# Per-sequence expert matmul with identity, then a condition-selected 128x128 matmul

A Trainium2 kernel in raw Bass, and a series of changes to it. Each change is traced through the code, then its result is given.

The kernel sorts 128 steps, each one sequence and one 512-column chunk, into groups that share a chunk of one expert's weights. In the steps' matmuls every fp32 operand is split into a high and a low float32r part, and the tensor engine sums three products into a `z_ps` bank, then multiplies by the split `a_full` into `out_ps`. Sync and scalar queues load, the vector engine adds the identity and transposes, the scalar engine rounds and evicts, and gpsimd and the vector engine subtract to get the low parts. The first four steps run piece by piece as a ramp while weights arrive; most later steps run in loops, with the vector engine preparing the next group's weights in the other half of `w_high` and `w_low`. Counting semaphores, several of them started above zero, order every reuse of a buffer.

## The inputs

The reference program's inputs, by name, type and shape:

~~~text
x: float32 [32, 128, 2048]
itok_B_0_15: int32 [32]
itok_B_3_7: int32 [32]
L0_cond_weights: float32 [16, 128, 128]
L1_cond_weight: float32 [8, 2048, 2048]
~~~

## The kernel

This version passes the check below.

~~~python
from contextlib import ExitStack
import concourse.bass as bass
from concourse import mybir
F32 = mybir.dt.float32
F32R = mybir.dt.float32r
I32 = mybir.dt.int32
ALU = mybir.AluOpType
COPY = mybir.ActivationFunctionType.Copy
AX_X = mybir.AxisListType.X
ds = bass.ds
P = 128
B = 32
T = 2048
NC = 512
CHUNKS = T // NC
STEPS = CHUNKS * B
KB = T // P
SQ = 32
QUAD = P // SQ
PIECES = 4
KP = KB // PIECES
PF = SQ * KP
XF = T // QUAD
OA = NC // SQ
WBUF = KB * NC
HALF = KP * NC // 2
RAMP = 4
AHEAD = 2
FORTH, BACK = (0, 2, 1, 3), (2, 0, 3, 1)
XQ = T // PIECES
EXPERTS = 8
MAXQ = 32
DMA = 16
def build(nc, x, cond, adapter, w0, w1, out):
    ctx = ExitStack()
    with ctx:
        def sb(name, shape, dt=F32):
            return ctx.enter_context(nc.sbuf_tensor(name, shape, dt))
        def ps(name, shape):
            return ctx.enter_context(nc.psum_tensor(name, shape, F32))
        def sem(name):
            return ctx.enter_context(nc.semaphore(name))
        w_high = sb("w_high", [P, 2 * WBUF], F32R)
        w_low = sb("w_low", [P, 2 * WBUF], F32R)
        w_nat = [sb(f"w_nat{s}", [P, OA * PF]) for s in range(2)]
        w_turn = [sb(f"w_turn{s}", [P, KP * NC]) for s in range(2)]
        x_nat = sb("x_nat", [P, QUAD * XF])
        x_turn = sb("x_turn", [P, KB * P])
        x_high = [sb(f"x_high{s}", [P, KB * P], F32R) for s in range(2)]
        x_low = [sb(f"x_low{s}", [P, KB * P], F32R) for s in range(2)]
        z_raw = sb("z_raw", [P, NC])
        z_high = sb("z_high", [P, NC], F32R)
        z_low = sb("z_low", [P, NC], F32R)
        a_full = [sb(f"a_full{s}", [P, P]) for s in range(2)]
        a_high = sb("a_high", [P, P], F32R)
        a_low = sb("a_low", [P, P], F32R)
        out_sb = [sb(f"out_sb{s}", [P, NC]) for s in range(2)]
        ident = sb("ident", [P, P])
        chunk_seq, counting, key_row, not_before, at_step, own, before, before_group, hot = (
            x_turn[:, i * P:(i + 1) * P] for i in range(9))
        by_group = hot[:, 0:2 * MAXQ]
        grid = x_turn[:, 9 * P:9 * P + EXPERTS * B].rearrange("p (e b) -> p e b", b=B)
        has = x_turn[:, 11 * P:11 * P + EXPERTS * B].rearrange("p (e b) -> p e b", b=B)
        small = x_turn[:, 13 * P:15 * P]
        counts, score, expert_no = (small[:, i * EXPERTS:(i + 1) * EXPERTS] for i in range(3))
        from_last, other, place, in_first, order = (small[:, 32 + i * B:32 + (i + 1) * B] for i in range(5))
        lead = small[0:1, 32 + 5 * B:32 + 5 * B + 8]
        part_i = sb("part_i", [P, 1], I32)
        seq_i = sb("seq_i", [P, 1], I32)
        quad_i = sb("quad_i", [P, 1], I32)
        ids_row = sb("ids_row", [P, B], I32)
        cond_i = sb("cond_i", [P, 1], I32)
        expert_i = sb("expert_i", [P, 1], I32)
        best_i = sb("best_i", [P, 1], I32)
        first_e = sb("first_e", [P, 1], I32)
        cols = sb("cols", [P, 16])
        COLS = ["seq", "cond", "result", "group", "first_row", "first_eye", "one",
                "quad", "key", "group_key", "rank", "start", "first", "row", "next_group", "expert"]
        def col(first, last=None):
            return cols[:, COLS.index(first):COLS.index(last or first) + 1]
        SEQ, COND, RESULT, GROUP = range(4)
        step_tab = sb("step_tab", [4, STEPS + 2], I32)
        buffer_tab = sb("buffer_tab", [4, STEPS + 2], I32)
        ROW, EYE, FIRST = range(3)
        group_tab = sb("group_tab", [3, 2 * MAXQ + 2], I32)
        first_row_tab = sb("first_row_tab", [1, 1], I32)
        first_seq_tab = sb("first_seq_tab", [1, 8], I32)
        z_ps = [ps(f"z_ps{s}", [P, NC]) for s in range(RAMP)]
        out_ps = ps("out_ps", [P, NC])
        group_ps, group_tab_ps, step_ps = z_ps[1][:, 0:1], z_ps[1][0:3, P:P + 2 * MAXQ], z_ps[0][0:4, 0:STEPS]
        ids_loaded = sem("ids_loaded")
        own_loaded = sem("own_loaded")
        consts_made = sem("consts_made")
        sort_step = sem("sort_step")
        sort_mm = sem("sort_mm")
        first_known = sem("first_known")
        tables_made = sem("tables_made")
        w_loaded = [sem(f"w_loaded{s}") for s in range(2)]
        w_diag = sem("w_diag")
        w_half_turned = sem("w_half_turned")
        w_turned = sem("w_turned")
        w_rounded = sem("w_rounded")
        w_ready = sem("w_ready")
        xq_loaded = [sem(f"xq_loaded{s}") for s in range(RAMP)]
        xq_turned = sem("xq_turned")
        xq_high_made = sem("xq_high_made")
        xq_split = sem("xq_split")
        x_loaded = sem("x_loaded")
        x_turned = sem("x_turned")
        x_high_made = sem("x_high_made")
        x_split = sem("x_split")
        a_loaded = [sem(f"a_loaded{s}") for s in range(2)]
        a_ready = sem("a_ready")
        a_high_made = sem("a_high_made")
        a_split = sem("a_split")
        gemm_done = sem("gemm_done")
        z_copied = sem("z_copied")
        z_split = sem("z_split")
        out_made = sem("out_made")
        out_copied = sem("out_copied")
        out_stored = [sem(f"out_stored{s}") for s in range(2)]
        ramp_high = [x_high[0][:], x_high[1][:]] + [w_high[:, WBUF + s * T:WBUF + (s + 1) * T] for s in (2, 3)]
        ramp_low = [x_low[0][:], x_low[1][:]] + [w_low[:, WBUF + s * T:WBUF + (s + 1) * T] for s in (2, 3)]
        block = ctx.enter_context(nc.Block())
        def by_step(eng, row, t, most, tab=step_tab):
            return eng.value_load(tab[row:row + 1, ds(t, 1)], min_val=0, max_val=most)
        def of_group(eng, row, q, most, least=0):
            return eng.value_load(group_tab[row:row + 1, ds(q, 1)], min_val=least, max_val=most)
        def count_groups(eng):
            return by_step(eng, GROUP, STEPS - 1, MAXQ - 1) + 1
        def load_sequence(eng, b):
            for j in range(QUAD):
                eng.dma_start(x_nat[j * SQ:(j + 1) * SQ, :].rearrange("p (a f) -> p a f", a=QUAD),
                              x[ds(b, 1), :, j * XF:(j + 1) * XF].rearrange("o (a p) f -> p (o a) f", p=SQ))\
                    .then_inc(x_loaded, DMA)
        rows = w1.rearrange("e o i -> (e o) i")
        def first_row(eng):
            return eng.value_load(first_row_tab[:], min_val=0, max_val=rows.shape[0] - NC)
        def first_seq(eng, s):
            return eng.value_load(first_seq_tab[:, s:s + 1], min_val=0, max_val=B - 1)
        def load_piece(eng, m, row, quads):
            chunk = rows[ds(row, NC), :].rearrange("(a p) i -> p a i", p=SQ)
            for j in quads:
                i0 = j * XF + m * PF
                eng.dma_start(w_nat[m % 2][j * SQ:(j + 1) * SQ, :].rearrange("p (a f) -> p a f", f=PF),
                              chunk[:, :, i0:i0 + PF]).then_inc(w_loaded[m % 2], DMA)
        def load_x_quarter(eng, m, s, b, quads):
            for j in quads:
                i0 = j * XF + m * PF
                eng.dma_start(x_nat[j * SQ:(j + 1) * SQ, s * XQ:(s + 1) * XQ].rearrange("p (a f) -> p a f", a=QUAD),
                              x[ds(b, 1), :, i0:i0 + PF].rearrange("o (a p) f -> p (o a) f", p=SQ))\
                    .then_inc(xq_loaded[s], DMA)
        @block.sync
        def _(sp):
            sp.dma_start(ids_row[:], adapter.partition_broadcast(P)).then_inc(ids_loaded, DMA)
            sp.dma_start(cond_i[:], bass.AP(cond.tensor, 0, [[0, CHUNKS], [1, B], [1, 1]])).then_inc(own_loaded, DMA)
            sp.dma_start(expert_i[:], bass.AP(adapter.tensor, 0, [[0, CHUNKS], [1, B], [1, 1]])).then_inc(own_loaded, DMA)
            sp.wait_ge(first_known, 2)
            seqs = {0: first_seq(sp, 0)}
            load_x_quarter(sp, 0, 0, seqs[0], FORTH)
            row0 = first_row(sp)
            seqs[2] = first_seq(sp, 2)
            sp.wait_ge(w_loaded[0], QUAD * DMA)
            load_x_quarter(sp, 0, 2, seqs[2], FORTH)
            for m in range(1, PIECES):
                sp.wait_ge(w_turned, m + 1)
                load_piece(sp, m, row0, FORTH)
                for s in (0, 2):
                    sp.wait_ge(xq_turned, (m - 1) * RAMP + s + 1)
                    load_x_quarter(sp, m, s, seqs[s], FORTH)
            sp.wait_ge(tables_made, 2)
            row1 = of_group(sp, ROW, 1, rows.shape[0] - NC)
            for i in range(AHEAD):
                b = by_step(sp, SEQ, RAMP + i, B - 1)
                for m in range(PIECES):
                    if i == 0:
                        sp.wait_ge(xq_turned, (PIECES - 1) * RAMP + m + 1)
                    else:
                        sp.wait_ge(x_turned, 2 * (RAMP + i - 1) + m // 2 + 1)
                    load_x_quarter(sp, m, m, b, FORTH)
            for m in range(PIECES):
                if m == 1:
                    sp.wait_ge(x_loaded, (RAMP + AHEAD + 1) * (QUAD * DMA))
                sp.wait_ge(w_turned, PIECES + m + 1)
                load_piece(sp, m, row1, FORTH)
            with sp.Fori(2, count_groups(sp)) as q:
                row = of_group(sp, ROW, q, rows.shape[0] - NC)
                for m in range(PIECES):
                    sp.wait_ge(w_turned, q * PIECES + m + 1)
                    load_piece(sp, m, row, FORTH)
        @block.gpsimd
        def _(pool):
            pool.sem_inc(x_split, 2 * RAMP)
            nc.gpsimd.iota(grid, [[1, EXPERTS], [0, B]], channel_multiplier=0,
                           allow_small_or_imprecise_dtypes=True).then_inc(consts_made, 1)
            nc.gpsimd.iota(expert_no, [[1, EXPERTS]], channel_multiplier=0,
                           allow_small_or_imprecise_dtypes=True).then_inc(consts_made, 1)
            nc.gpsimd.iota(from_last, [[-1, B]], base=B, channel_multiplier=0,
                           allow_small_or_imprecise_dtypes=True).then_inc(consts_made, 1)
            nc.gpsimd.memset(ident[:], 0.0).then_inc(consts_made, 1)
            nc.gpsimd.iota(chunk_seq.rearrange("p (c b) -> p c b", b=B), [[512, CHUNKS], [1, B]], channel_multiplier=0,
                           allow_small_or_imprecise_dtypes=True).then_inc(consts_made, 1)
            nc.gpsimd.iota(counting, [[1, P]], channel_multiplier=0,
                           allow_small_or_imprecise_dtypes=True).then_inc(consts_made, 1)
            nc.gpsimd.iota(part_i[:], [[0, 1]], channel_multiplier=1).then_inc(consts_made, 1)
            pool.wait_ge(consts_made, 4)
            nc.gpsimd.affine_select(out=ident[:], in_=ident[:], compare_op=ALU.not_equal, fill=1.0, base=0,
                                    pattern=[[-1, P]], channel_multiplier=1).then_inc(consts_made, 1)
            pool.wait_ge(consts_made, CONSTS)
            def x_rest(t, s):
                for h in range(2):
                    half = slice(h * T // 2, (h + 1) * T // 2)
                    pool.wait_ge(x_high_made, t * 2 + (h + 1))
                    nc.gpsimd.tensor_tensor(x_low[s][:, half], x_turn[:, half], x_high[s][:, half], ALU.subtract)\
                        .then_inc(x_split, 1)
            def z_rest(t):
                pool.wait_ge(z_copied, 2 * t + 2)
                nc.gpsimd.tensor_tensor(z_low[:], z_raw[:], z_high[:], ALU.subtract).then_inc(z_split, 1)
            def add_eye(s, loads):
                pool.wait_ge(a_loaded[s], loads * DMA)
                nc.gpsimd.tensor_tensor(a_full[s][:], a_full[s][:], ident[:], ALU.add).then_inc(a_ready, 1)
            def a_rest(t, s):
                pool.wait_ge(a_high_made, t + 1)
                nc.gpsimd.tensor_tensor(a_low[:], a_full[s][:], a_high[:], ALU.subtract).then_inc(a_split, 1)
            for m in range(PIECES):
                for s in range(RAMP):
                    part = slice(m * XQ, (m + 1) * XQ)
                    pool.wait_ge(xq_high_made, m * RAMP + s + 1)
                    nc.gpsimd.tensor_tensor(ramp_low[s][:, part], x_turn[:, s * XQ:(s + 1) * XQ], ramp_high[s][:, part],
                                            ALU.subtract).then_inc(xq_split, 1)
                if m == 0:
                    add_eye(0, 1)
                if m == 1:
                    a_rest(0, 0)
                    add_eye(1, 1)
            add_eye(0, 2)
            z_rest(0)
            a_rest(1, 1)
            z_rest(1)
            a_rest(2, 0)
            z_rest(2)
            add_eye(1, 2)
            a_rest(3, 1)
            z_rest(3)
            add_eye(0, 3)
            a_rest(4, 0)
            with pool.Fori(RAMP // 2, STEPS // 2 - 1) as p:
                for s in (1, 0):
                    t = 2 * p + (2 - s)
                    z_rest(t - 1)
                    x_rest(t + 1, 1 - s)
                    add_eye(s, p + (2 - s))
                    a_rest(t, s)
            z_rest(STEPS - 2)
            add_eye(1, STEPS // 2)
            a_rest(STEPS - 1, 1)
        @block.scalar
        def _(act):
            act.sem_inc(out_copied, 1)
            act.sem_inc(x_loaded, (RAMP + AHEAD) * QUAD * DMA)
            act.sem_inc(x_high_made, 2 * RAMP)
            def load_x(t):
                load_sequence(act, by_step(act, SEQ, t, B - 1))
            def load_a(t, s):
                c = by_step(act, COND, t, w0.shape[0] - 1)
                act.dma_start(a_full[s][:], w0[ds(c, 1), :, :].rearrange("o c d -> (o c) d"))\
                    .then_inc(a_loaded[s], DMA)
            def take_x(t, s):
                for h in range(2):
                    half = slice(h * T // 2, (h + 1) * T // 2)
                    act.wait_ge(x_turned, t * 2 + (h + 1))
                    nc.scalar.activation(x_high[s][:, half], x_turn[:, half], COPY).then_inc(x_high_made, 1)
            def take_z(t, s, raw=True):
                act.wait_ge(gemm_done, t + 2)
                if raw:
                    nc.scalar.activation(z_raw[:], z_ps[s][:], COPY).then_inc(z_copied, 1)
                nc.scalar.activation(z_high[:], z_ps[s][:], COPY).then_inc(z_copied, 1)
            def evict(t, s, stored):
                at = by_step(act, RESULT, t, B * P * T - NC)
                if stored is not None:
                    act.wait_ge(out_stored[s], stored * DMA)
                act.wait_ge(out_made, t + 1)
                nc.scalar.activation(out_sb[s][:], out_ps[:], COPY).then_inc(out_copied, 1)
                return at
            def store(t, s, at):
                act.wait_ge(out_copied, t + 2)
                act.dma_start(bass.AP(out.tensor, at, [[T, P], [1, NC]]), out_sb[s][:]).then_inc(out_stored[s], DMA)
            def take_a(t, s):
                act.wait_ge(a_ready, t + 1)
                nc.scalar.activation(a_high[:], a_full[s][:], COPY).then_inc(a_high_made, 1)
            def beside(t, s, stored, more=True):
                take_z(t - 1, 1 - s)
                if more:
                    take_x(t + 1, 1 - s)
                    load_x(t + 2)
                    act.wait_ge(a_split, t)
                    load_a(t + 1, 1 - s)
                store(t - 1, 1 - s, evict(t - 1, 1 - s, stored))
                take_a(t, s)
            act.wait_ge(consts_made, CONSTS)
            nc.scalar.activation(out_sb[0][:, 0:1], ident[:, 0:1], COPY)
            act.wait_ge(first_known, 1)
            load_piece(act, 0, first_row(act), BACK)
            act.wait_ge(first_known, 2)
            seqs = {s: first_seq(act, s) for s in (1, 3)}
            load_x_quarter(act, 0, 1, seqs[1], BACK)
            def round_w(m, h):
                if h == 0:
                    act.wait_ge(w_half_turned, m + 1)
                else:
                    act.wait_ge(w_turned, m + 3)
                at = m * KP * NC + h * HALF
                nc.scalar.activation(w_high[:, at:at + HALF], w_turn[m % 2][:, h * HALF:(h + 1) * HALF], COPY)\
                    .then_inc(w_rounded, 1)
            def round_x_quarter(m, s):
                act.wait_ge(xq_turned, m * RAMP + s + 1)
                nc.scalar.activation(ramp_high[s][:, m * XQ:(m + 1) * XQ], x_turn[:, s * XQ:(s + 1) * XQ], COPY)\
                    .then_inc(xq_high_made, 1)
            for m in range(PIECES):
                if m == 0:
                    round_x_quarter(m, 0)
                round_w(m, 0)
                if m > 0:
                    round_x_quarter(m, 0)
                round_w(m, 1)
                for s in range(1, RAMP):
                    round_x_quarter(m, s)
                    if m == 0 and s == 1:
                        load_x_quarter(act, 0, 3, seqs[3], BACK)
                    if s in seqs and m < PIECES - 1:
                        load_x_quarter(act, m + 1, s, seqs[s], BACK)
                if m == 0:
                    act.wait_ge(tables_made, 2)
                    load_a(0, 0)
                    load_a(1, 1)
                if m == 1:
                    take_a(0, 0)
                if m == 2:
                    act.wait_ge(a_split, 1)
                    load_a(2, 0)
            take_z(0, 0)
            take_x(4, 0)
            at = evict(0, 0, None)
            take_a(1, 1)
            take_z(1, 1)
            store(0, 0, at)
            act.wait_ge(a_split, 2)
            load_a(3, 1)
            take_x(5, 1)
            load_x(6)
            at = evict(1, 1, None)
            take_a(2, 0)
            take_z(2, 2)
            store(1, 1, at)
            act.wait_ge(a_split, 3)
            load_a(4, 0)
            at = evict(2, 0, 1)
            take_a(3, 1)
            take_z(3, 3)
            store(2, 0, at)
            act.wait_ge(a_split, 4)
            load_a(5, 1)
            at = evict(3, 1, 1)
            take_a(4, 0)
            store(3, 1, at)
            with act.Fori(RAMP // 2, STEPS // 2 - 1) as p:
                beside(2 * p + 1, 1, p)
                beside(2 * p + 2, 0, p)
            beside(STEPS - 1, 1, STEPS // 2 - 1, more=False)
            take_z(STEPS - 1, 1, raw=False)
            store(STEPS - 1, 1, evict(STEPS - 1, 1, STEPS // 2 - 1))
            for s in range(2):
                act.wait_ge(out_stored[s], STEPS // 2 * DMA)
        @block.vector
        def _(dve):
            done = [0]
            def link(instruction):
                done[0] += 1
                instruction.then_inc(sort_step, 1)
                dve.wait_ge(sort_step, done[0])
            dve.sem_inc(w_turned, 2)
            dve.sem_inc(x_turned, 2 * RAMP)
            nc.vector.memset(cols[:], 0.0).then_inc(sort_step, 1)
            nc.vector.memset(step_tab[:], 0).then_inc(sort_step, 1)
            done[0] = 2
            dve.wait_ge(consts_made, CONSTS)
            nc.vector.tensor_scalar(seq_i[:], part_i[:], B - 1, None, ALU.bitwise_and).then_inc(sort_step, 1)
            nc.vector.tensor_scalar(quad_i[:], part_i[:], P - B, None, ALU.bitwise_and).then_inc(sort_step, 1)
            done[0] += 2
            dve.wait_ge(sort_step, done[0])
            nc.vector.tensor_copy(col("seq"), seq_i[:]).then_inc(sort_step, 1)
            nc.vector.tensor_copy(col("quad"), quad_i[:]).then_inc(sort_step, 1)
            nc.vector.tensor_scalar(col("result"), quad_i[:], float(NC // B), None, ALU.mult).then_inc(sort_step, 1)
            nc.vector.memset(col("one"), 1.0).then_inc(sort_step, 1)
            done[0] += 4
            dve.wait_ge(sort_step, done[0])
            link(nc.vector.scalar_tensor_tensor(out=col("result"), in0=col("seq"), scalar=float(P * T),
                                                in1=col("result"), op0=ALU.mult, op1=ALU.add))
            dve.wait_ge(ids_loaded, DMA)
            link(nc.vector.tensor_tensor(has, ids_row[:].unsqueeze(1).to_broadcast([P, EXPERTS, B]), grid, ALU.is_equal))
            link(nc.vector.tensor_reduce(counts, has, AX_X, ALU.add))
            link(nc.vector.scalar_tensor_tensor(out=score, in0=counts, scalar=float(EXPERTS), in1=expert_no,
                                                op0=ALU.mult, op1=ALU.add))
            link(nc.vector.tensor_reduce(best_i[:], score, AX_X, ALU.max))
            link(nc.vector.tensor_scalar(first_e[:], best_i[:], EXPERTS - 1, None, ALU.bitwise_and))
            nc.vector.tensor_scalar(first_row_tab[:], first_e[0:1, :], T.bit_length() - 1, None, ALU.logical_shift_left)\
                .then_inc(first_known, 1)
            link(nc.vector.tensor_tensor(in_first, ids_row[:], first_e[:].to_broadcast([P, B]), ALU.is_equal))
            link(nc.vector.tensor_tensor(order, in_first, from_last, ALU.mult))
            link(nc.vector.max(lead, order[0:1, :]))
            nc.vector.tensor_scalar(first_seq_tab[:], lead, -1.0, float(B), ALU.mult, ALU.add).then_inc(first_known, 1)
            link(nc.vector.tensor_tensor(other, ids_row[:], first_e[:].to_broadcast([P, B]), ALU.not_equal))
            link(nc.vector.scalar_tensor_tensor(out=place, in0=ids_row[:], scalar=1.0, in1=other,
                                                op0=ALU.add, op1=ALU.mult))
            link(nc.vector.scalar_tensor_tensor(
                out=key_row.rearrange("p (c b) -> p c b", b=B),
                in0=place.unsqueeze(1).to_broadcast([P, CHUNKS, B]), scalar=float(B),
                in1=chunk_seq.rearrange("p (c b) -> p c b", b=B), op0=ALU.mult, op1=ALU.add))
            link(nc.vector.tensor_tensor(own, key_row, ident[:], ALU.mult))
            link(nc.vector.reduce_sum(col("key"), own, AX_X))
            nc.vector.tensor_scalar(before, key_row, col("key"), None, ALU.is_lt).then_inc(sort_step, 1)
            nc.vector.tensor_tensor(col("group_key"), col("key"), col("seq"), ALU.subtract).then_inc(sort_step, 1)
            nc.vector.tensor_scalar(not_before, key_row, col("key"), None, ALU.is_ge).then_inc(sort_step, 1)
            done[0] += 3
            dve.wait_ge(sort_step, done[0])
            nc.vector.tensor_scalar(before_group, key_row, col("group_key"), None, ALU.is_lt).then_inc(sort_step, 1)
            nc.vector.reduce_sum(col("rank"), before, AX_X).then_inc(sort_step, 1)
            done[0] += 2
            dve.wait_ge(sort_step, done[0])
            link(nc.vector.reduce_sum(col("start"), before_group, AX_X))
            link(nc.vector.tensor_tensor(col("first"), col("rank"), col("start"), ALU.is_equal))
            assert done[0] == RANKED
            nc.vector.tensor_scalar(at_step, counting, col("rank"), None, ALU.is_equal).then_inc(sort_step, 1)
            dve.wait_ge(own_loaded, 2 * DMA)
            nc.vector.tensor_copy(col("cond"), cond_i[:]).then_inc(sort_step, 1)
            nc.vector.tensor_copy(col("expert"), expert_i[:]).then_inc(sort_step, 1)
            nc.vector.tensor_scalar(col("row"), col("quad"), float(NC // B), None, ALU.mult).then_inc(sort_step, 1)
            nc.vector.tensor_tensor(col("first_eye"), col("quad"), col("first"), ALU.mult).then_inc(sort_step, 1)
            done[0] += 5
            dve.wait_ge(sort_step, done[0])
            link(nc.vector.scalar_tensor_tensor(out=col("row"), in0=col("expert"), scalar=float(T),
                                                in1=col("row"), op0=ALU.mult, op1=ALU.add))
            nc.vector.tensor_tensor(col("first_row"), col("row"), col("first"), ALU.mult).then_inc(sort_step, 1)
            dve.wait_ge(sort_mm, 1)
            nc.vector.tensor_scalar(col("group"), group_ps, -1.0, None, ALU.add).then_inc(sort_step, 1)
            nc.vector.tensor_copy(col("next_group"), group_ps).then_inc(sort_step, 1)
            done[0] += 3
            dve.wait_ge(sort_step, done[0])
            nc.vector.tensor_scalar(by_group[:, 0:MAXQ], counting[:, 0:MAXQ], col("group"), None,
                                    ALU.is_equal).then_inc(sort_step, 1)
            nc.vector.tensor_scalar(by_group[:, MAXQ:], counting[:, 0:MAXQ], col("next_group"), None,
                                    ALU.is_ge).then_inc(sort_step, 1)
            done[0] += 2
            assert done[0] == GROUPED
            dve.wait_ge(sort_mm, 2)
            nc.vector.tensor_copy(group_tab[:, 0:2 * MAXQ], group_tab_ps).then_inc(tables_made, 1)
            dve.wait_ge(sort_mm, 3)
            link(nc.vector.tensor_copy(step_tab[:, 0:STEPS], step_ps))
            nc.vector.tensor_scalar(buffer_tab[:], step_tab[:], 1, WBUF.bit_length() - 1, ALU.bitwise_and,
                                    ALU.logical_shift_left).then_inc(tables_made, 1)
            def add_identity(n, m, eye):
                squares = bass.AP(w_nat[m % 2], m * KP * PF, [[OA * PF, P], [PF + SQ, KP], [1, SQ]])
                one = ident[:, ds(eye, SQ)].unsqueeze(1).to_broadcast([P, KP, SQ])
                nc.vector.tensor_tensor(squares, squares, one, ALU.add).then_inc(w_diag, 1)
                dve.wait_ge(w_diag, n + 1)
            def turn(m, r0, r1):
                nat = w_nat[m % 2][:].rearrange("p (a r c) -> p r a c", r=KP, c=SQ)
                turned = w_turn[m % 2][:].rearrange("p (r a c) -> p r a c", r=KP, c=SQ)
                return nc.vector.transpose(turned[:, r0:r1], nat[:, r0:r1])
            def turn_x_by_quarters(i):
                for m in range(PIECES):
                    dve.wait_ge(xq_loaded[m], (PIECES + i + 1) * (QUAD * DMA))
                    if i == 0:
                        dve.wait_ge(xq_split, (PIECES - 1) * RAMP + m + 1)
                    else:
                        dve.wait_ge(x_split, 2 * (RAMP + i - 1) + m // 2 + 1)
                    part = slice(m * XQ, (m + 1) * XQ)
                    turned = nc.vector.transpose(x_turn[:, part].rearrange("p (k a c) -> p k a c", a=QUAD, c=SQ),
                                                 x_nat[:, part].rearrange("p (a k c) -> p k a c", a=QUAD, c=SQ))
                    if m % 2 == 1:
                        turned.then_inc(x_turned, 1)
            def low_x(i):
                for h in range(2):
                    half = slice(h * T // 2, (h + 1) * T // 2)
                    dve.wait_ge(x_high_made, 2 * (RAMP + i) + h + 1)
                    nc.vector.tensor_tensor(x_low[i][:, half], x_turn[:, half], x_high[i][:, half], ALU.subtract)\
                        .then_inc(x_split, 1)
            def turn_x(t, ahead):
                dve.wait_ge(x_loaded, t * (QUAD * DMA) + (ahead + 1) * (QUAD * DMA))
                for h in range(2):
                    blocks = slice(h * KB // 2, (h + 1) * KB // 2)
                    dve.wait_ge(x_split, t * 2 + (2 * ahead - 1 + h))
                    nc.vector.transpose(x_turn[:].rearrange("p (k a c) -> p k a c", a=QUAD, c=SQ)[:, blocks],
                                        x_nat[:].rearrange("p (a k c) -> p k a c", a=QUAD, c=SQ)[:, blocks])\
                        .then_inc(x_turned, 1)
            def turn_x_quarter(m, s):
                dve.wait_ge(xq_loaded[s], (m + 1) * (QUAD * DMA))
                if m > 0:
                    dve.wait_ge(xq_split, (m - 1) * RAMP + s + 1)
                part = slice(s * XQ, (s + 1) * XQ)
                nc.vector.transpose(x_turn[:, part].rearrange("p (k a c) -> p k a c", a=QUAD, c=SQ),
                                    x_nat[:, part].rearrange("p (a k c) -> p k a c", a=QUAD, c=SQ)).then_inc(xq_turned, 1)
            def low_half(m, h):
                at = m * KP * NC + h * HALF
                dve.wait_ge(w_rounded, 2 * m + h + 1)
                return nc.vector.tensor_tensor(w_low[:, at:at + HALF], w_turn[m % 2][:, h * HALF:(h + 1) * HALF],
                                               w_high[:, at:at + HALF], ALU.subtract)
            for m in range(PIECES):
                if m == 0:
                    turn_x_quarter(m, 0)
                dve.wait_ge(w_loaded[m % 2], (m // 2 + 1) * (QUAD * DMA))
                add_identity(m, m, 0)
                if m >= 2:
                    dve.wait_ge(w_ready, m - 1)
                turn(m, 0, KP // 2).then_inc(w_half_turned, 1)
                if m > 0:
                    turn_x_quarter(m, 0)
                turn(m, KP // 2, KP).then_inc(w_turned, 1)
                if m == 0:
                    turn_x_quarter(m, 1)
                low_half(m, 0)
                if m > 0:
                    turn_x_quarter(m, 1)
                low_half(m, 1).then_inc(w_ready, 1)
                turn_x_quarter(m, 2)
                turn_x_quarter(m, 3)
            def prepare(q, buf, eye, m):
                n = q * PIECES + m
                at = buf * WBUF + m * KP * NC
                high = w_high[:, at:at + KP * NC]
                low = w_low[:, at:at + KP * NC]
                dve.wait_ge(w_loaded[m % 2], (q * 2 + m // 2 + 1) * (QUAD * DMA))
                add_identity(n, m, eye)
                dve.wait_ge(w_ready, n - 1)
                turn(m, 0, KP).then_inc(w_turned, 1)
                dve.wait_ge(w_turned, n + 3)
                nc.vector.tensor_copy(high, w_turn[m % 2][:]).then_inc(w_rounded, 1)
                dve.wait_ge(w_rounded, n + PIECES + 1)
                nc.vector.tensor_tensor(low, w_turn[m % 2][:], high, ALU.subtract).then_inc(w_ready, 1)
            def turn_ahead(start, end):
                with dve.If(end > start):
                    with dve.Fori(start, end) as t:
                        turn_x(t, 2)
            def beside_first():
                eye = of_group(dve, EYE, 1, P - SQ)
                end = of_group(dve, FIRST, MAXQ + 1, STEPS - 1, RAMP)
                for i in range(AHEAD):
                    turn_x_by_quarters(i)
                    low_x(i)
                prepare(1, 1, eye, 0)
                with dve.If(end > 4):
                    turn_x(4, 2)
                prepare(1, 1, eye, 1)
                with dve.If(end > 5):
                    turn_x(5, 2)
                dve.wait_ge(gemm_done, 4)
                prepare(1, 1, eye, 2)
                dve.wait_ge(gemm_done, 5)
                prepare(1, 1, eye, 3)
                turn_ahead(6, end)
            def beside(q, buf):
                eye = of_group(dve, EYE, q + 1, P - SQ)
                start = of_group(dve, FIRST, q + MAXQ, STEPS - 1, RAMP)
                end = of_group(dve, FIRST, q + (MAXQ + 1), STEPS - 1, RAMP)
                dve.wait_ge(gemm_done, start + 1)
                for m in range(PIECES):
                    prepare(q + 1, buf, eye, m)
                    if m == 0:
                        turn_x(start, 2)
                    elif m < PIECES - 1:
                        with dve.If(end > start + m):
                            turn_x(start, m + 2)
                    else:
                        turn_ahead(start + m, end)
            beside_first()
            with dve.Fori(1, count_groups(dve) - 1, 2) as q:
                beside(q, 0)
                beside(q + 1, 1)
            last_start = of_group(dve, FIRST, count_groups(dve) + (MAXQ - 1), STEPS - 1, RAMP)
            turn_ahead(last_start, STEPS - 1)
            dve.wait_ge(z_copied, 2 * STEPS - 1)
            nc.vector.tensor_tensor(z_low[:], z_ps[1][:], z_high[:], ALU.subtract).then_inc(z_split, 1)
        @block.tensor
        def _(pe):
            pe.sem_inc(gemm_done, 1)
            pe.wait_ge(sort_step, RANKED)
            nc.tensor.matmul(group_ps, not_before, col("first"), start=True, stop=True).then_inc(sort_mm, 1)
            pe.wait_ge(sort_step, GROUPED)
            nc.tensor.matmul(group_tab_ps, col("first_row", "one"), by_group, start=True, stop=True).then_inc(sort_mm, 1)
            nc.tensor.matmul(step_ps, col("seq", "group"), at_step, start=True, stop=True).then_inc(sort_mm, 1)
            pe.wait_ge(tables_made, 2)
            def of_step(t):
                return by_step(pe, GROUP, t, MAXQ - 1), by_step(pe, GROUP, t, WBUF, buffer_tab)
            def high_passes(t, s, q, at, first=0, end=KB):
                for k in range(first, end):
                    if k % (KB // 2) == 0:
                        pe.wait_ge(x_high_made, t * 2 + (1 + 2 * k // KB))
                    if k % KP == 0:
                        pe.wait_ge(w_ready, q * PIECES + (k // KP + 1))
                    xs = x_high[s][:, k * P:(k + 1) * P]
                    nc.tensor.matmul(z_ps[s][:], xs, w_high[:, ds(at + k * NC, NC)], start=(k == 0), stop=False)
                    nc.tensor.matmul(z_ps[s][:], xs, w_low[:, ds(at + k * NC, NC)], start=False, stop=False)
            def low_pass(t, s, at):
                for k in range(KB):
                    if k % (KB // 2) == 0:
                        pe.wait_ge(x_split, t * 2 + (1 + 2 * k // KB))
                    xs = x_low[s][:, k * P:(k + 1) * P]
                    last = nc.tensor.matmul(z_ps[s][:], xs, w_high[:, ds(at + k * NC, NC)],
                                            start=False, stop=(k == KB - 1))
                last.then_inc(gemm_done, 1)
            def by_a(t, copies):
                pe.wait_ge(z_copied, copies)
                pe.wait_ge(a_split, t + 1)
                pe.wait_ge(out_copied, t + 1)
                nc.tensor.matmul(out_ps[:], a_high[:], z_high[:], start=True, stop=False)
                nc.tensor.matmul(out_ps[:], a_low[:], z_high[:], start=False, stop=False)
                pe.wait_ge(z_split, t + 1)
                nc.tensor.matmul(out_ps[:], a_high[:], z_low[:], start=False, stop=True).then_inc(out_made, 1)
            def step(t, s):
                q, at = of_step(t)
                high_passes(t, s, q, at)
                by_a(t - 1, t * 2)
                low_pass(t, s, at)
            def x_by_w(xs, ws, m, s, halves, stop=False):
                for k in range(m * KP + halves[0] * KP // 2, m * KP + (halves[-1] + 1) * KP // 2):
                    if ws is w_high and xs is ramp_high and k % (KP // 2) == 0:
                        pe.wait_ge(w_rounded, 2 * k // KP + 1)
                    last = nc.tensor.matmul(z_ps[s][:], xs[s][:, k * P:(k + 1) * P], ws[:, k * NC:(k + 1) * NC],
                                            start=(k == 0 and ws is w_high and xs is ramp_high),
                                            stop=(stop and k == KB - 1))
                return last
            def high_high(m, s, halves=(0, 1)):
                pe.wait_ge(xq_high_made, m * RAMP + s + 1)
                x_by_w(ramp_high, w_high, m, s, halves)
            def low_high(m, s, halves=(0, 1)):
                pe.wait_ge(xq_split, m * RAMP + s + 1)
                x_by_w(ramp_low, w_high, m, s, halves)
            def high_low(m, s):
                pe.wait_ge(w_ready, m + 1)
                return x_by_w(ramp_high, w_low, m, s, (0, 1), stop=True)
            def ramp_piece(m, s):
                high_high(m, s)
                low_high(m, s)
                return high_low(m, s)
            for h in range(2):
                high_high(0, 0, (h,))
                low_high(0, 0, (h,))
            high_high(0, 1)
            high_low(0, 0)
            low_high(0, 1)
            high_low(0, 1)
            for s in range(2, RAMP):
                ramp_piece(0, s)
            for m in range(1, PIECES - 1):
                for s in range(RAMP):
                    ramp_piece(m, s)
            for s in range(RAMP):
                if s == RAMP - 1:
                    by_a(0, 2)
                ramp_piece(PIECES - 1, s).then_inc(gemm_done, 1)
            q, at = of_step(RAMP)
            high_passes(RAMP, 0, q, at, 0, KP)
            by_a(1, 4)
            high_passes(RAMP, 0, q, at, KP, 3 * KP)
            by_a(2, 6)
            high_passes(RAMP, 0, q, at, 3 * KP)
            low_pass(RAMP, 0, at)
            by_a(3, 8)
            with nc.Fori(RAMP // 2, STEPS // 2 - 1, engines=(mybir.EngineType.PE,), hint_back_edge=True) as p:
                step(2 * p + 1, 1)
                step(2 * p + 2, 0)
            step(STEPS - 1, 1)
            by_a(STEPS - 1, 2 * STEPS - 1)
CONSTS = 8
RANKED = 29
GROUPED = 40
_INS = ["x", "itok_B_0_15", "itok_B_3_7", "L0_cond_weights", "L1_cond_weight"]
def kernel(**inputs):
    import numpy as np
    import concourse.bacc as bacc
    from concourse.bass_utils import run_bass_kernel_spmd
    nc = bacc.Bacc("TRN2", target_bir_lowering=False, num_devices=1, dynamic_dma_scratch_size=1024)
    arrays, args = {}, []
    for name in _INS:
        a = np.ascontiguousarray(inputs[name])
        arrays[f"in_{name}"] = a
        args.append(nc.dram_tensor(f"in_{name}", a.shape, mybir.dt.from_np(a.dtype), kind="ExternalInput").ap())
    args.append(nc.dram_tensor("out", (B, P, T), F32, kind="ExternalOutput").ap())
    build(nc, *args)
    r = run_bass_kernel_spmd(nc, [arrays], core_ids=[0])
    return r.results[0]["out"]
~~~

## The check

Each version is built for the chip and then run in the instruction-level simulator with its race detector on. The run must end, and the outputs must be finite and agree with the reference within bounds. A version can fail by a data race (a PSUM bank conflict among them), a semaphore race, a deadlock, NaN or inf, wrong values, a read of memory that it has not written, or a refusal by the build. The simulator fills memory that was never written with NaN and refuses most reads of bytes that still belong to an earlier tile.

## Change 1, to the kernel above

~~~diff
--- before.py
+++ after.py
@@ -207,8 +207,8 @@
             nc.gpsimd.affine_select(out=ident[:], in_=ident[:], compare_op=ALU.not_equal, fill=1.0, base=0,
                                     pattern=[[-1, P]], channel_multiplier=1).then_inc(consts_made, 1)
             pool.wait_ge(consts_made, CONSTS)
-            def x_rest(t, s):
-                for h in range(2):
+            def x_rest(t, s, halves=(0, 1)):
+                for h in halves:
                     half = slice(h * T // 2, (h + 1) * T // 2)
                     pool.wait_ge(x_high_made, t * 2 + (h + 1))
                     nc.gpsimd.tensor_tensor(x_low[s][:, half], x_turn[:, half], x_high[s][:, half], ALU.subtract)\
@@ -235,13 +235,16 @@
                     add_eye(1, 1)
             add_eye(0, 2)
             z_rest(0)
+            x_rest(4, 0)
             a_rest(1, 1)
             z_rest(1)
             a_rest(2, 0)
             z_rest(2)
             add_eye(1, 2)
+            x_rest(5, 1, (0,))
             a_rest(3, 1)
             z_rest(3)
+            x_rest(5, 1, (1,))
             add_eye(0, 3)
             a_rest(4, 0)
             with pool.Fori(RAMP // 2, STEPS // 2 - 1) as p:
@@ -346,12 +349,12 @@
             store(0, 0, at)
             act.wait_ge(a_split, 2)
             load_a(3, 1)
-            take_x(5, 1)
-            load_x(6)
             at = evict(1, 1, None)
             take_a(2, 0)
             take_z(2, 2)
             store(1, 1, at)
+            take_x(5, 1)
+            load_x(6)
             act.wait_ge(a_split, 3)
             load_a(4, 0)
             at = evict(2, 0, 1)
@@ -479,12 +482,6 @@
                                                  x_nat[:, part].rearrange("p (a k c) -> p k a c", a=QUAD, c=SQ))
                     if m % 2 == 1:
                         turned.then_inc(x_turned, 1)
-            def low_x(i):
-                for h in range(2):
-                    half = slice(h * T // 2, (h + 1) * T // 2)
-                    dve.wait_ge(x_high_made, 2 * (RAMP + i) + h + 1)
-                    nc.vector.tensor_tensor(x_low[i][:, half], x_turn[:, half], x_high[i][:, half], ALU.subtract)\
-                        .then_inc(x_split, 1)
             def turn_x(t, ahead):
                 dve.wait_ge(x_loaded, t * (QUAD * DMA) + (ahead + 1) * (QUAD * DMA))
                 for h in range(2):
@@ -544,17 +541,17 @@
             def beside_first():
                 eye = of_group(dve, EYE, 1, P - SQ)
                 end = of_group(dve, FIRST, MAXQ + 1, STEPS - 1, RAMP)
-                for i in range(AHEAD):
-                    turn_x_by_quarters(i)
-                    low_x(i)
+                turn_x_by_quarters(0)
+                turn_x_by_quarters(1)
+                dve.wait_ge(z_split, RAMP)
                 prepare(1, 1, eye, 0)
+                prepare(1, 1, eye, 1)
                 with dve.If(end > 4):
                     turn_x(4, 2)
-                prepare(1, 1, eye, 1)
+                dve.wait_ge(gemm_done, 4)
+                prepare(1, 1, eye, 2)
                 with dve.If(end > 5):
                     turn_x(5, 2)
-                dve.wait_ge(gemm_done, 4)
-                prepare(1, 1, eye, 2)
                 dve.wait_ge(gemm_done, 5)
                 prepare(1, 1, eye, 3)
                 turn_ahead(6, end)
~~~

The change moves the `x_low` subtraction for steps 4 and 5 from the vector engine to `x_rest` on gpsimd, and shifts `take_x(5, 1)`, `load_x(6)` and `turn_x` later. Two things are to be checked: whether `z_split` reaches `RAMP` without needing the `prepare(1, 1, eye, 0)` that waits for it, and whether `x_split` covers every read of an `x_turn` half before its overwrite.

`z_split` rises once per `z_rest`. The fourth follows `take_z(3, 3)`, which the scalar engine issues after `evict(2, 0, 1)`, hence after `by_a(2, 6)`. The tensor engine reaches that behind twelve blocks of step 4's `high_passes`, which with step 4 in group 0 wait for `w_ready` 1, 2 and 3; the ramp has raised 4. `take_x(5, 1)` needs `x_turned` 12, given by `turn_x_by_quarters(1)` ahead of the new wait. Only ids that give all eight experts exactly four of the 32 sequences put step 4 in group 1 and close a circle; with any others group 0 has five or more steps, and the wait is met.

`x_split` starts at 8; `x_rest(4, 0)` makes it 9 and 10, the step-5 calls 11 and 12. Each subtraction first waits for `x_high_made` 9 to 12, so the scalar engine's read of that half is covered too. `turn_x_by_quarters(1)` waits for 9, 9, 10, 10 and `turn_x(4, 2)` for 11 and 12, so every half is read before it is overwritten.

Verdict: it passes the check.

Result: the version passed the check.

## Change 2, on top of change 1

~~~diff
--- before.py
+++ after.py
@@ -26,6 +26,7 @@
 HALF = KP * NC // 2
 RAMP = 4
 AHEAD = 2
+WARM = 9
 FORTH, BACK = (0, 2, 1, 3), (2, 0, 3, 1)
 XQ = T // PIECES
 EXPERTS = 8
@@ -238,13 +239,13 @@
             x_rest(4, 0)
             a_rest(1, 1)
             z_rest(1)
+            x_rest(5, 1, (0,))
             a_rest(2, 0)
             z_rest(2)
+            x_rest(5, 1, (1,))
             add_eye(1, 2)
-            x_rest(5, 1, (0,))
             a_rest(3, 1)
             z_rest(3)
-            x_rest(5, 1, (1,))
             add_eye(0, 3)
             a_rest(4, 0)
             with pool.Fori(RAMP // 2, STEPS // 2 - 1) as p:
@@ -349,12 +350,12 @@
             store(0, 0, at)
             act.wait_ge(a_split, 2)
             load_a(3, 1)
+            take_x(5, 1)
+            load_x(6)
             at = evict(1, 1, None)
             take_a(2, 0)
             take_z(2, 2)
             store(1, 1, at)
-            take_x(5, 1)
-            load_x(6)
             act.wait_ge(a_split, 3)
             load_a(4, 0)
             at = evict(2, 0, 1)
@@ -543,11 +544,10 @@
                 end = of_group(dve, FIRST, MAXQ + 1, STEPS - 1, RAMP)
                 turn_x_by_quarters(0)
                 turn_x_by_quarters(1)
-                dve.wait_ge(z_split, RAMP)
+                with dve.If(end > 4):
+                    turn_x(4, 2)
                 prepare(1, 1, eye, 0)
                 prepare(1, 1, eye, 1)
-                with dve.If(end > 4):
-                    turn_x(4, 2)
                 dve.wait_ge(gemm_done, 4)
                 prepare(1, 1, eye, 2)
                 with dve.If(end > 5):
@@ -586,6 +586,9 @@
             nc.tensor.matmul(group_tab_ps, col("first_row", "one"), by_group, start=True, stop=True).then_inc(sort_mm, 1)
             nc.tensor.matmul(step_ps, col("seq", "group"), at_step, start=True, stop=True).then_inc(sort_mm, 1)
             pe.wait_ge(tables_made, 2)
+            def warm_up():
+                for _ in range(WARM):
+                    nc.tensor.matmul(out_ps[:, 0:P], ident[:], ident[:], start=True, stop=True)
             def of_step(t):
                 return by_step(pe, GROUP, t, MAXQ - 1), by_step(pe, GROUP, t, WBUF, buffer_tab)
             def high_passes(t, s, q, at, first=0, end=KB):
@@ -639,6 +642,7 @@
                 high_high(m, s)
                 low_high(m, s)
                 return high_low(m, s)
+            warm_up()
             for h in range(2):
                 high_high(0, 0, (h,))
                 low_high(0, 0, (h,))
~~~

The change adds nine warm-up matmuls into `out_ps`, drops the `z_split` wait, and moves `turn_x(4, 2)` and the step-5 `take_x`, `load_x(6)` and `x_rest` earlier. Two things are to be checked: whether `by_a` overwrites everything `warm_up` leaves in `out_ps` before it is read, and whether the `x_loaded` and `x_split` counts `turn_x(4, 2)` awaits arrive without `prepare(1, 1, eye, 0)`.

`warm_up` follows `pe.wait_ge(tables_made, 2)`, which the vector engine raised after waiting for `consts_made` 8, so `ident` is finished. It writes columns 0 to 127 of `out_ps`, one 2 KiB bank. `by_a(0, 2)` opens with a `start=True` matmul over all 128 partitions and 512 columns; by the Trainium skill's PSUM page this clears the bank's written bits and overwrites. `evict(0, 0, None)` reads first, after `out_made` 1, so nothing of the warm-up is left.

`load_x(6)` takes `x_loaded` from 384 to the awaited 448. Ahead of it stand `a_split` 2, whose chain runs through `by_a(0, 2)`, and `take_x(5, 1)`, which needs `x_turned` 12 from `turn_x_by_quarters(1)`. `x_rest(5, 1, (0,))` gives `x_split` 11. The 12 comes behind `a_rest(2, 0)`, thus behind `evict(1, 1, None)` and `by_a(1, 4)`, which follows step 4's first four blocks. Under `dve.If(end > 4)` step 4 is in group 0, so they wait for `w_ready` 1, raised in the ramp. `z_rest(2)`, also ahead of it, needs `gemm_done` 4 from the ramp. Neither count needs a `prepare`.

Verdict: it passes the check.

Result: the version passed the check.

## Change 3, on top of change 1

~~~diff
--- before.py
+++ after.py
@@ -26,6 +26,7 @@
 HALF = KP * NC // 2
 RAMP = 4
 AHEAD = 2
+WARM = 9
 FORTH, BACK = (0, 2, 1, 3), (2, 0, 3, 1)
 XQ = T // PIECES
 EXPERTS = 8
@@ -238,13 +239,13 @@
             x_rest(4, 0)
             a_rest(1, 1)
             z_rest(1)
+            x_rest(5, 1, (0,))
             a_rest(2, 0)
             z_rest(2)
+            x_rest(5, 1, (1,))
             add_eye(1, 2)
-            x_rest(5, 1, (0,))
             a_rest(3, 1)
             z_rest(3)
-            x_rest(5, 1, (1,))
             add_eye(0, 3)
             a_rest(4, 0)
             with pool.Fori(RAMP // 2, STEPS // 2 - 1) as p:
@@ -349,12 +350,12 @@
             store(0, 0, at)
             act.wait_ge(a_split, 2)
             load_a(3, 1)
+            take_x(5, 1)
+            load_x(6)
             at = evict(1, 1, None)
             take_a(2, 0)
             take_z(2, 2)
             store(1, 1, at)
-            take_x(5, 1)
-            load_x(6)
             act.wait_ge(a_split, 3)
             load_a(4, 0)
             at = evict(2, 0, 1)
@@ -542,9 +543,8 @@
                 eye = of_group(dve, EYE, 1, P - SQ)
                 end = of_group(dve, FIRST, MAXQ + 1, STEPS - 1, RAMP)
                 turn_x_by_quarters(0)
+                prepare(1, 1, eye, 0)
                 turn_x_by_quarters(1)
-                dve.wait_ge(z_split, RAMP)
-                prepare(1, 1, eye, 0)
                 prepare(1, 1, eye, 1)
                 with dve.If(end > 4):
                     turn_x(4, 2)
@@ -618,37 +618,24 @@
                 high_passes(t, s, q, at)
                 by_a(t - 1, t * 2)
                 low_pass(t, s, at)
-            def x_by_w(xs, ws, m, s, halves, stop=False):
-                for k in range(m * KP + halves[0] * KP // 2, m * KP + (halves[-1] + 1) * KP // 2):
-                    if ws is w_high and xs is ramp_high and k % (KP // 2) == 0:
+            def ramp_piece(m, s):
+                ks = range(m * KP, (m + 1) * KP)
+                pe.wait_ge(xq_high_made, m * RAMP + s + 1)
+                for k in ks:
+                    if k % (KP // 2) == 0:
                         pe.wait_ge(w_rounded, 2 * k // KP + 1)
-                    last = nc.tensor.matmul(z_ps[s][:], xs[s][:, k * P:(k + 1) * P], ws[:, k * NC:(k + 1) * NC],
-                                            start=(k == 0 and ws is w_high and xs is ramp_high),
-                                            stop=(stop and k == KB - 1))
+                    nc.tensor.matmul(z_ps[s][:], ramp_high[s][:, k * P:(k + 1) * P], w_high[:, k * NC:(k + 1) * NC],
+                                     start=(k == 0), stop=False)
+                pe.wait_ge(xq_split, m * RAMP + s + 1)
+                for k in ks:
+                    nc.tensor.matmul(z_ps[s][:], ramp_low[s][:, k * P:(k + 1) * P], w_high[:, k * NC:(k + 1) * NC],
+                                     start=False, stop=False)
+                pe.wait_ge(w_ready, m + 1)
+                for k in ks:
+                    last = nc.tensor.matmul(z_ps[s][:], ramp_high[s][:, k * P:(k + 1) * P], w_low[:, k * NC:(k + 1) * NC],
+                                            start=False, stop=(k == KB - 1))
                 return last
-            def high_high(m, s, halves=(0, 1)):
-                pe.wait_ge(xq_high_made, m * RAMP + s + 1)
-                x_by_w(ramp_high, w_high, m, s, halves)
-            def low_high(m, s, halves=(0, 1)):
-                pe.wait_ge(xq_split, m * RAMP + s + 1)
-                x_by_w(ramp_low, w_high, m, s, halves)
-            def high_low(m, s):
-                pe.wait_ge(w_ready, m + 1)
-                return x_by_w(ramp_high, w_low, m, s, (0, 1), stop=True)
-            def ramp_piece(m, s):
-                high_high(m, s)
-                low_high(m, s)
-                return high_low(m, s)
-            for h in range(2):
-                high_high(0, 0, (h,))
-                low_high(0, 0, (h,))
-            high_high(0, 1)
-            high_low(0, 0)
-            low_high(0, 1)
-            high_low(0, 1)
-            for s in range(2, RAMP):
-                ramp_piece(0, s)
-            for m in range(1, PIECES - 1):
+            for m in range(PIECES - 1):
                 for s in range(RAMP):
                     ramp_piece(m, s)
             for s in range(RAMP):
~~~

The change moves `prepare(1, 1, eye, 0)` between the two `turn_x_by_quarters` calls, drops the `z_split` wait, brings step-5 work forward, and makes every ramp piece run three whole passes. Two things are to be checked: whether that `prepare` gets its `w_loaded` count without `turn_x_by_quarters(1)`, and whether `ramp_piece` keeps the needed waits and a single `start` per `z_ps` bank.

`prepare(1, 1, eye, 0)` waits for `w_loaded[0]` 192. Ramp pieces 0 and 2 gave 128, and sync's first `load_piece(sp, m, row1, FORTH)` gives 64. Ahead of it on sync stand the step-5 quarter loads, which wait for `x_turned` 9, 9, 10, 10, all raised by `turn_x_by_quarters(0)`, and then `w_turned` 5, reached in the ramp. The piece lands at `WBUF`, while `ramp_high[2]` begins at `WBUF + 2 * T`, so the running ramp keeps its data.

`ramp_piece` waits for `xq_high_made` before `ramp_high`, for `w_rounded` 2m+1 and 2m+2 before the halves of `w_high`, for `xq_split` before `ramp_low` and for `w_ready` m+1 before `w_low`. `start=(k == 0)` stands in the first pass alone, so in the ramp each `z_ps[s]` bank has one start and 47 accumulating matmuls.

`turn_x(4, 2)` needs `x_split` 12, which comes behind `by_a(1, 4)`; under `end > 4` the only `w_ready` count that step 4 awaits there is 1. No circle forms.

Verdict: it passes the check.

Result: the version passed the check.

## Change 4, to the kernel above

~~~diff
--- before.py
+++ after.py
@@ -207,8 +207,8 @@
             nc.gpsimd.affine_select(out=ident[:], in_=ident[:], compare_op=ALU.not_equal, fill=1.0, base=0,
                                     pattern=[[-1, P]], channel_multiplier=1).then_inc(consts_made, 1)
             pool.wait_ge(consts_made, CONSTS)
-            def x_rest(t, s):
-                for h in range(2):
+            def x_rest(t, s, halves=(0, 1)):
+                for h in halves:
                     half = slice(h * T // 2, (h + 1) * T // 2)
                     pool.wait_ge(x_high_made, t * 2 + (h + 1))
                     nc.gpsimd.tensor_tensor(x_low[s][:, half], x_turn[:, half], x_high[s][:, half], ALU.subtract)\
@@ -233,10 +233,12 @@
                 if m == 1:
                     a_rest(0, 0)
                     add_eye(1, 1)
-            add_eye(0, 2)
             z_rest(0)
+            x_rest(4, 0, (0,))
             a_rest(1, 1)
             z_rest(1)
+            x_rest(4, 0, (1,))
+            add_eye(0, 2)
             a_rest(2, 0)
             z_rest(2)
             add_eye(1, 2)
~~~

The change lets `x_rest` take single halves, adds gpsimd calls of it for step 4, and moves `add_eye(0, 2)` after `z_rest(1)`. Two things are to be checked: whether `add_eye(0, 2)` raises `a_ready` in time for `take_a(2, 0)`, and whether each step-4 half of `x_low[0]` has one writer and adds one to `x_split`.

`add_eye(0, 2)` is the third call to raise `a_ready`, and `take_a(2, 0)` waits for 3. Gpsimd now reaches it after `a_rest(1, 1)`, `z_rest(1)` and both step-4 halves, which need `a_high_made` 2, `z_copied` 4 and `x_high_made` 10. The scalar engine raises these in `take_a(1, 1)`, `take_z(1, 1)` and `take_x(4, 0)`, all ahead of `take_a(2, 0)`, so this order holds.

`low_x(0)` still runs on the vector engine. For half 0 it waits for `x_high_made` 9 and writes columns 0 to 1023 of `x_low[0]`; `x_rest(4, 0, (0,))` waits for the same 9 and writes the same columns. Gpsimd's tie to the vector engine runs through `take_x(4, 0)` and `x_turned` 9, raised at quarter 1 of `turn_x_by_quarters(0)`, ahead of `low_x(0)`. Neither write waits for the other: a data race on `x_low[0]`.

Step 4 also adds four to `x_split`. `low_x(0)` alone reaches 10, so `turn_x_by_quarters(1)` can overwrite `x_turn` before gpsimd reads it, which harms a chip too. The double write of half 0 is met before that overwrite.

Verdict: it fails with a data race.

Result: the version failed with a data race.

~~~text
RaceCondition: Single-core race (core 0)
WRITE(x_low0) without proper synchronization with prior op WRITE(x_low0) which is DVE instruction #86, but this WRITE is only synchronized with DVE instructions through #83.
Prior Instruction I-1775 : DVE TensorTensor wait:S[x_high_made]>=9 out=[dt.float32r@x_low0_set:[[2048, 128], [1, 1024]]] in=[dt.float32@x_turn_set:[[2048, 128], [1, 1024]], dt.float32r@x_high0_set:[[2048, 128], [1, 1024]]] op=AluOpType.subtract  update:S[x_split]++1
Current Instruction I-775 :  PL TensorTensor wait:S[x_high_made]>=9 out=[dt.float32r@x_low0_set:[[2048, 128], [1, 1024]]] in=[dt.float32@x_turn_set:[[2048, 128], [1, 1024]], dt.float32r@x_high0_set:[[2048, 128], [1, 1024]]] op=AluOpType.subtract  update:S[x_split]++1
~~~

## Change 5, on top of change 3

~~~diff
--- before.py
+++ after.py
@@ -26,7 +26,6 @@
 HALF = KP * NC // 2
 RAMP = 4
 AHEAD = 2
-WARM = 9
 FORTH, BACK = (0, 2, 1, 3), (2, 0, 3, 1)
 XQ = T // PIECES
 EXPERTS = 8
@@ -239,13 +238,13 @@
             x_rest(4, 0)
             a_rest(1, 1)
             z_rest(1)
-            x_rest(5, 1, (0,))
             a_rest(2, 0)
             z_rest(2)
-            x_rest(5, 1, (1,))
             add_eye(1, 2)
+            x_rest(5, 1, (0,))
             a_rest(3, 1)
             z_rest(3)
+            x_rest(5, 1, (1,))
             add_eye(0, 3)
             a_rest(4, 0)
             with pool.Fori(RAMP // 2, STEPS // 2 - 1) as p:
@@ -350,12 +349,12 @@
             store(0, 0, at)
             act.wait_ge(a_split, 2)
             load_a(3, 1)
-            take_x(5, 1)
-            load_x(6)
             at = evict(1, 1, None)
             take_a(2, 0)
             take_z(2, 2)
             store(1, 1, at)
+            take_x(5, 1)
+            load_x(6)
             act.wait_ge(a_split, 3)
             load_a(4, 0)
             at = evict(2, 0, 1)
@@ -511,14 +510,10 @@
                 if m >= 2:
                     dve.wait_ge(w_ready, m - 1)
                 turn(m, 0, KP // 2).then_inc(w_half_turned, 1)
-                if m > 0:
-                    turn_x_quarter(m, 0)
+                turn_x_quarter(m, 0)
                 turn(m, KP // 2, KP).then_inc(w_turned, 1)
-                if m == 0:
-                    turn_x_quarter(m, 1)
                 low_half(m, 0)
-                if m > 0:
-                    turn_x_quarter(m, 1)
+                turn_x_quarter(m, 1)
                 low_half(m, 1).then_inc(w_ready, 1)
                 turn_x_quarter(m, 2)
                 turn_x_quarter(m, 3)
~~~

The change removes `WARM`, puts `take_x(5, 1)`, `load_x(6)` and `x_rest(5, 1)` later again, and makes two `turn_x_quarter` calls in the ramp loop unconditional. Two things are to be checked: whether `load_x(6)` raises `x_loaded` without needing `prepare(1, 1, eye, 1)`, and whether each `x_turn` quarter is transposed once per piece, so that `xq_turned` matches the counts its waiters use.

`load_x(6)` follows `evict(1, 1, None)`, which needs `by_a(1, 4)`. Step 4's first four blocks ahead of that wait for `w_ready` 1 or 5, from the ramp or `prepare(1, 1, eye, 0)`. `take_z(2, 2)` needs `gemm_done` 4 and `take_x(5, 1)` needs `x_turned` 12, from the ramp and `turn_x_by_quarters(1)`. All precede `prepare(1, 1, eye, 1)`, so no circle forms here.

The ramp loop still opens with `if m == 0:` and `turn_x_quarter(m, 0)`. That makes `xq_turned` 1, on which `round_x_quarter(0, 0)` reads `x_turn[:, 0:512]`. After `add_identity` and the first `turn`, the now unconditional call writes the same 512 columns again. It waits only for `xq_loaded[0]` 64, already met, because its `xq_split` wait stands under `if m > 0:`. The waits in between, `w_loaded[0]` and `w_diag`, say nothing of the scalar read, so write and read race on `x_turn`.

The extra call also makes `xq_turned` 2 before quarter 1 is turned, so `round_x_quarter(0, 1)` can read stale columns on a chip. The second transpose comes earlier and is met first.

Verdict: it fails with a data race.

Result: the version failed with a data race.

~~~text
RaceCondition: Single-core race (core 0)
WRITE(x_turn) without proper synchronization with prior op READ(x_turn) which is Activation instruction #10, but this WRITE is only synchronized with Activation instructions through #0.
Prior Instruction I-948 : ACT Activation wait:S[xq_turned]>=1 out=[dt.float32r@x_high0_set:[[2048, 128], [1, 512]]] in=[dt.float32@x_turn_set:[[2048, 128], [1, 512]], 0, 1, 0] func=ActivationFunctionType.Copy  update:S[xq_high_made]++1
Current Instruction I-1673 : DVE StreamTranspose wait:S[xq_loaded0]>=64 out=[dt.float32@x_turn_set:[[2048, 128], [1, 512]]] in=[dt.float32@x_nat_set:[[2048, 128], [32, 4], [128, 4], [1, 32]]]  update:S[xq_turned]++1
~~~
